# Mamba selective-scan block followed by a top-2 mixture-of-experts layer

A Trainium2 kernel in raw Bass, and a series of changes to it. Each change is traced through the code, then its result is given.

The kernel cuts 8 sequences of 1024 tokens into 16 chunks of 512 and runs one instruction stream per engine, ordered only by hand-written semaphores. `steps` software-pipelines the work: in step `q` the engines scan chunk `q` in 16 units, run the normalisation, projections, convolution and softplus of chunk `q + 1`, and run the output projection, router and experts of chunk `q - 1`. The sync engine issues all loads and stores, including bounces through DRAM that replicate the scan operands over partitions. Many SBUF buffers alternate by chunk, unit, channel or expert parity, and PSUM is split into `fr`, `mo` and `yps`, each used as two alternating halves. Chunks with `pq == 0` start a sequence from a zero state and save their final states in `carry` for the chunk that follows.

## The inputs

The reference program's inputs, by name, type and shape:

~~~text
L0_attn_x: float32 [8, 1024, 256]
L0_attn_ln_g: float32 [256]
L0_attn_ln_b: float32 [256]
L0_attn_W_in: float32 [1024, 256]
L0_attn_conv_w: float32 [512, 4]
L0_attn_conv_b: float32 [512]
L0_attn_W_xp: float32 [48, 512]
L0_attn_W_dt: float32 [512, 16]
L0_attn_b_dt: float32 [512]
L0_attn_A_log: float32 [512, 16]
L0_attn_D: float32 [512]
L0_attn_W_out: float32 [256, 512]
L0_ffn_router_w: float32 [256, 8]
L0_ffn_router_b: float32 [8]
L0_ffn_we_gate: float32 [8, 256, 256]
L0_ffn_we_up: float32 [8, 256, 256]
L0_ffn_we_down: float32 [8, 256, 256]
~~~

## The kernel

This version passes the check below.

~~~python
from contextlib import ExitStack
import numpy as np
import concourse.bass as bass
from concourse import mybir
F32 = mybir.dt.float32
U32 = mybir.dt.uint32
ALU = mybir.AluOpType
ACT = mybir.ActivationFunctionType
P = 128
BATCH, SEQ, DM = 8, 1024, 256
DI, NS, TAPS, RANK = 512, 16, 4, 16
NE = 8
T = 512
NQ = BATCH * SEQ // T
NT = T // P
DC = DM // P
CC = DI // P
R = 4
G = NS // R
J = P // 32
UN = CC * G
EPS = 1e-5
FT_X, FT_U, FT_Z, FT_XD, FT_DT = 0, DC, DC + CC, DC + 2 * CC, DC + 2 * CC + 1
FT = FT_DT + CC
TP_O, TP_A, TP_B, TP_E = 0, 1, 2, 3
EXPERT_PIECES = []
for _e in range(NE):
    EXPERT_PIECES += [("gu", _e, 0), ("gu", _e, 1)]
    if _e:
        EXPERT_PIECES.append(("down", _e - 1, 0))
EXPERT_PIECES.append(("down", NE - 1, 0))
TP = TP_E + len(EXPERT_PIECES)
RELEASE = []
for _k in range(TP):
    _who = "act" if _k == TP_A or (_k >= TP_E and EXPERT_PIECES[_k - TP_E][0] == "down") else "dve"
    RELEASE.append((_who, sum(r[0] == _who for r in RELEASE) + 1))
REL_N = {w: sum(r[0] == w for r in RELEASE) for w in ("act", "dve")}
DOWN_AT = {p[1]: TP_E + k for k, p in enumerate(EXPERT_PIECES) if p[0] == "down"}
def mamba_moe(nc, x, w_in, w_xp, w_dt, w_out, w_moe, chan, a_log, ln_gb, r_w, r_b, consts, out):
    with ExitStack() as ctx:
        def sb(name, shape, dt=F32):
            return ctx.enter_context(nc.sbuf_tensor(name, shape, dt))
        def sem(name):
            return ctx.enter_context(nc.semaphore(name))
        w_in_s = sb("w_in_s", [P, DC, 2 * DI])
        w_xp_s = sb("w_xp_s", [P, CC, RANK + 2 * NS])
        w_dt_s = sb("w_dt_s", [P, DI])
        w_out_s = sb("w_out_s", [P, CC, DM])
        chan_s = sb("chan_s", [P, CC, TAPS + 3])
        a_s = sb("a_s", [P, UN, J])
        ln_s = sb("ln_s", [P, 2, DC])
        rw_s = sb("rw_s", [P, DC, NE])
        rb_s = sb("rb_s", [P, NE])
        const_s = sb("const_s", [P, P + 32 + NE])
        ident = const_s[:, 0:P]
        sumsel = const_s[:, P:P + 32]
        iota = const_s[:, P + 32:P + 32 + NE]
        nhalf = sb("nhalf", [P, NT])
        eps = sb("eps", [P, NT])
        w_e = sb("w_e", [P, 2, DC * 2 * DM + 2 * DM])
        xin = sb("xin", [P, NT, DM])
        xs = sb("xs", [P, 2, NT, DM])
        xn = sb("xn", [P, NT, DM])
        xnT = sb("xnT", [P, DC, T])
        stats = sb("stats", [P, 2, NT, 6])
        mv = sb("mv", [P, 2, NT, 2])
        rst = sb("rst", [P, 2, NT, 4])
        ubuf = sb("ubuf", [P, 2, T + TAPS - 1])
        halo = sb("halo", [P, CC, TAPS - 1])
        uc = sb("uc", [P, 2, CC, T])
        sz = sb("sz", [P, 2, CC, T])
        xd = sb("xd", [P, T])
        t_e = sb("t_e", [P, T])
        t_r = sb("t_r", [P, T])
        t_m = sb("t_m", [P, T])
        dtb = sb("dtb", [P, 2, T])
        dtub = sb("dtub", [P, 2, T])
        b_bc = sb("b_bc", [P, G, T])
        c_bc = sb("c_bc", [P, G, T])
        rep_dt = sb("rep_dt", [P, 2, J, T])
        rep_dtu = sb("rep_dtu", [P, 2, J, T])
        dA = sb("dA", [P, 2, J, T])
        dBu = sb("dBu", [P, 2, J, T])
        carry = sb("carry", [P, UN, J])
        x2 = sb("x2", [P, NT, DM])
        xf = sb("xf", [P, NT, DM])
        xfT = sb("xfT", [P, DC, T])
        lg = sb("lg", [P, NT, NE])
        mx = sb("mx", [P, NT, 8])
        ix = sb("ix", [P, NT, 8], U32)
        ixf = sb("ixf", [P, NT, 2])
        gap = sb("gap", [P, NT, 4])
        wts = sb("wts", [P, 2, NT, NE])
        th = sb("th", [P, 2, T])
        hT = sb("hT", [P, 2, 2, T])
        fr = ctx.enter_context(nc.psum_tensor("fr", [P, 2, 512], F32))
        mo = ctx.enter_context(nc.psum_tensor("mo", [P, 2, 2, 512], F32))
        yps = ctx.enter_context(nc.psum_tensor("yps", [P, 2, 512], F32))
        bc_d = nc.dram_tensor("bc_d", (2 * NS, T), F32, kind="Internal").ap()
        dt_d = nc.dram_tensor("dt_d", (2, 2, CC, P, T), F32, kind="Internal").ap()
        s_w = sem("s_w")
        s_init = sem("s_init")
        s_a = sem("s_a")
        s_x = sem("s_x")
        s_xs = sem("s_xs")
        s_bn = sem("s_bn")
        s_agg = sem("s_agg")
        s_mv = sem("s_mv")
        s_rs = sem("s_rs")
        s_pow = sem("s_pow")
        s_y = sem("s_y")
        s_xn = sem("s_xn")
        s_fr = sem("s_fr")
        s_fra = sem("s_fra")
        s_frd = sem("s_frd")
        s_xnT = sem("s_xnT")
        s_u = sem("s_u")
        s_tap = sem("s_tap")
        s_conv = sem("s_conv")
        s_uc = sem("s_uc")
        s_sz = sem("s_sz")
        s_xd = sem("s_xd")
        s_bcw = sem("s_bcw")
        s_abs = sem("s_abs")
        s_e = sem("s_e")
        s_l = sem("s_l")
        s_m = sem("s_m")
        s_sp = sem("s_sp")
        s_dt = sem("s_dt")
        s_dtw = [sem(f"s_dtw{i}") for i in range(2)]
        s_bc = [sem(f"s_bc{g}") for g in range(G)]
        s_rdt = [sem(f"s_rdt{i}") for i in range(2)]
        s_rdtu = [sem(f"s_rdtu{i}") for i in range(2)]
        s_exp = sem("s_exp")
        s_dbu = sem("s_dbu")
        s_scan = sem("s_scan")
        s_carry = sem("s_carry")
        s_hc = sem("s_hc")
        s_ymm = sem("s_ymm")
        s_yd = sem("s_yd")
        s_yg = sem("s_yg")
        s_mo = sem("s_mo")
        s_moa = sem("s_moa")
        s_mod = sem("s_mod")
        s_x2 = sem("s_x2")
        s_mv2 = sem("s_mv2")
        s_pow2 = sem("s_pow2")
        s_rs2 = sem("s_rs2")
        s_xf = sem("s_xf")
        s_xfT = sem("s_xfT")
        s_lg = sem("s_lg")
        s_gap = sem("s_gap")
        s_ge = sem("s_ge")
        s_wts = sem("s_wts")
        s_th = sem("s_th")
        s_ga = sem("s_ga")
        s_h = sem("s_h")
        s_sc = sem("s_sc")
        s_acc = sem("s_acc")
        s_we = [sem(f"s_we{i}") for i in range(2)]
        s_out = sem("s_out")
        LG = 9
        x_v = x.rearrange("b (h i p) d -> (b h) p i d", h=SEQ // T, p=P)
        out_v = out.rearrange("b (h i p) d -> (b h) p i d", h=SEQ // T, p=P)
        def chunk(v, q):
            return v[q] if isinstance(q, int) else v[bass.ds(q, 1)].rearrange("a p i d -> p (a i) d")
        def wait(eng, s, value):
            if isinstance(value, int) and value <= 0:
                return
            eng.wait_ge(s, value)
        def counts(eng, *values):
            return [v if isinstance(v, int) else eng.snap(eng.to_reg(v), min_val=0, max_val=1 << 15) for v in values]
        def steps(eng, step):
            step(0, 0, True, False)
            step(1, 1, True, True)
            with eng.Fori(0, (NQ - 4) // 2) as i:
                step(i * 2 + 2, 0, True, True)
                step(i * 2 + 3, 1, True, True)
            step(NQ - 2, 0, True, True)
            step(NQ - 1, 1, False, True)
            step(NQ, 0, None, True)
        def pieces(n):
            lo, hi = max(0, 2 * (n - 3)), min(len(EXPERT_PIECES), 2 * (n - 2))
            return range(lo, hi) if n >= 3 else range(0)
        block = ctx.enter_context(nc.Block())
        @block.sync
        def _(sp):
            for dst, src in ((w_in_s, w_in), (w_xp_s, w_xp), (w_dt_s, w_dt), (w_out_s, w_out), (chan_s, chan),
                             (a_s, a_log), (ln_s, ln_gb), (rw_s, r_w), (rb_s, r_b), (const_s, consts)):
                sp.dma_start(dst[:], src).then_inc(s_w, 16)
            def number(q):
                return q if isinstance(q, int) else sp.snap(q, min_val=0, max_val=NQ - 1)
            def load_x(q):
                at = number(q)
                wait(sp, s_xs, q)
                sp.dma_start(xin[:], chunk(x_v, at)).then_inc(s_x, 16)
            def store_bc(q):
                wait(sp, s_xd, q + 1)
                sp.dma_start(bc_d, xd[RANK:RANK + 2 * NS, :]).then_inc(s_bcw, 16)
            def load_bc(q, g):
                stored, used = counts(sp, 16 * q + 16, UN * q - G + g + 1)
                wait(sp, s_bcw, stored)
                wait(sp, s_dbu, used)
                wait(sp, s_hc, used)
                for dst, row in ((b_bc, 0), (c_bc, NS)):
                    for r in range(R):
                        src = bc_d[row + R * g + r:row + R * g + r + 1, :].to_broadcast([32, T])
                        sp.dma_start(dst[32 * r:32 * r + 32, g, :], src).then_inc(s_bc[g], 16)
            def store_dt(q, pq, c):
                wait(sp, s_dt, CC * q + c + 1)
                sp.dma_start(dt_d[pq, 0, c], dtb[:, c % 2, :]).then_inc(s_dtw[c % 2], 16)
                sp.dma_start(dt_d[pq, 1, c], dtub[:, c % 2, :]).then_inc(s_dtw[c % 2], 16)
            def load_rep(q, pq, c):
                stored, used = counts(sp, 32 * (2 * q + c // 2 + 1), G * (CC * q + c - 1))
                wait(sp, s_dtw[c % 2], stored)
                wait(sp, s_exp, used)
                wait(sp, s_dbu, used)
                for k, (dst, s) in enumerate(((rep_dt, s_rdt), (rep_dtu, s_rdtu))):
                    src = dt_d[pq, k, c].rearrange("(j d) t -> d j t", j=J)
                    for r in range(R):
                        sp.dma_start(dst[32 * r:32 * r + 32, c % 2], src).then_inc(s[c % 2], 16)
            def load_expert(q, e):
                wait(sp, s_mo, TP * (q if e >= 2 else q - 1) + DOWN_AT[(e - 2) % NE] + 1)
                sp.dma_start(w_e[:, e % 2, :], w_moe[e]).then_inc(s_we[e % 2], 16)
            def step(q, pq, front, tail):
                scan = front is not None
                if scan:
                    load_rep(q, pq, 1)
                if front:
                    load_x(q + 1)
                for n in range(UN):
                    if scan and n == 4:
                        load_rep(q, pq, 2)
                    if scan and n == 8:
                        load_rep(q, pq, 3)
                    if front and n == 9:
                        store_bc(q + 1)
                    if front and n in (10, 11, 12, 13):
                        store_dt(q + 1, 1 - pq, n - 10)
                    if front and n == 13:
                        load_rep(q + 1, 1 - pq, 0)
                    if front and n >= 13:
                        load_bc(q + 1, n - 13)
                    if tail:
                        for k in pieces(n):
                            kind, e, _ = EXPERT_PIECES[k]
                            if kind == "down" and e + 2 < NE:
                                load_expert(q - 1, e + 2)
                if front:
                    load_bc(q + 1, G - 1)
                if tail:
                    at = number(q - 1)
                    wait(sp, s_acc, NE * (q - 1) + NE)
                    sp.dma_start(chunk(out_v, at), x2[:]).then_inc(s_out, 16)
                if scan:
                    load_expert(q, 0)
                    load_expert(q, 1)
            load_x(0)
            store_bc(0)
            for g in range(G):
                load_bc(0, g)
            for c in range(CC):
                store_dt(0, 0, c)
            load_rep(0, 0, 0)
            steps(sp, step)
            sp.wait_ge(s_out, 16 * NQ)
        @block.tensor
        def _(pe):
            pe.wait_ge(s_w, 160)
            pe.wait_ge(s_init, 2)
            def front_tile(q, pq, k):
                wait(pe, s_fra, FT * q + k - 1)
                j = (k - 2) % FT
                if j >= FT_DT:
                    wait(pe, s_frd, CC * (q if k >= 2 else q - 1) + j - FT_DT + 1)
                return fr[:, (FT * pq + k) % 2, :]
            def transpose_x(q, pq):
                for c in range(DC):
                    dst = front_tile(q, pq, FT_X + c)
                    wait(pe, s_xn, q + 1)
                    for i in range(NT):
                        last = pe.transpose(dst[:, i * P:(i + 1) * P], xn[:, i, c * P:(c + 1) * P], ident)
                    last.then_inc(s_fr, 1)
            def in_proj(q, pq, k, ch):
                dst = front_tile(q, pq, k)
                wait(pe, s_xnT, DC * (q + 1))
                for c in range(DC):
                    last = pe.matmul(dst, w_in_s[:, c, ch * P:(ch + 1) * P], xnT[:, c, :], start=c == 0, stop=c == DC - 1)
                last.then_inc(s_fr, 1)
            def x_proj(q, pq):
                dst = front_tile(q, pq, FT_XD)
                wait(pe, s_uc, CC * (q + 1))
                for c in range(CC):
                    last = pe.matmul(dst[0:RANK + 2 * NS, :], w_xp_s[:, c, :], uc[:, pq, c, :], start=c == 0, stop=c == CC - 1)
                last.then_inc(s_fr, 1)
            def dt_proj(q, pq, c):
                dst = front_tile(q, pq, FT_DT + c)
                wait(pe, s_xd, q + 1)
                pe.matmul(dst, w_dt_s[:, c * P:(c + 1) * P], xd[:], start=True, stop=True).then_inc(s_fr, 1)
            def unit(q, n):
                c, g = n // G, n % G
                if g == 0:
                    wait(pe, s_yg, CC * q + c - 1)
                wait(pe, s_hc, UN * q + n + 1)
                for j in range(J):
                    last = pe.matmul(yps[32 * j:32 * j + 32, c % 2, :], sumsel, dA[:, n % 2, j, :],
                                     start=g == 0, stop=g == G - 1)
                last.then_inc(s_ymm, 1)
            def tail_pair(q, pq, k):
                who, count = RELEASE[(k - 2) % TP]
                wait(pe, s_moa if who == "act" else s_mod, REL_N[who] * (q if k >= 2 else q - 1) + count)
                return mo[:, (TP * pq + k) % 2]
            def out_proj(q, pq):
                dst = tail_pair(q, pq, TP_O).rearrange("p a (b d) -> p (a b) d", d=DM)
                wait(pe, s_yg, CC * (q + 1))
                for i in range(NT):
                    for c in range(CC):
                        last = pe.matmul(dst[:, i, :], sz[:, pq, c, i * P:(i + 1) * P], w_out_s[:, c, :],
                                         start=c == 0, stop=c == CC - 1)
                last.then_inc(s_mo, 1)
            def transpose_xf(q, pq):
                dst = tail_pair(q, pq, TP_A)
                wait(pe, s_xf, q + 1)
                for c in range(DC):
                    for i in range(NT):
                        last = pe.transpose(dst[:, c, i * P:(i + 1) * P], xf[:, i, c * P:(c + 1) * P], ident)
                last.then_inc(s_mo, 1)
            def router(q, pq):
                dst = tail_pair(q, pq, TP_B)
                wait(pe, s_xfT, q + 1)
                for i in range(NT):
                    for c in range(DC):
                        last = pe.matmul(dst[:, 0, i * NE:(i + 1) * NE], xfT[:, c, i * P:(i + 1) * P], rw_s[:, c, :],
                                         start=c == 0, stop=c == DC - 1)
                last.then_inc(s_mo, 1)
            def expert(q, pq, k):
                kind, e, f = EXPERT_PIECES[k]
                dst = tail_pair(q, pq, TP_E + k)
                w = w_e[:, e % 2, :]
                if kind == "gu":
                    wait(pe, s_we[e % 2], 16 * ((NE // 2) * q + e // 2 + 1))
                    for a in range(2):
                        for c in range(DC):
                            col = c * 2 * DM + a * DM + f * P
                            last = pe.matmul(dst[:, a, :], w[:, col:col + P], xfT[:, c, :], start=c == 0, stop=c == DC - 1)
                else:
                    wait(pe, s_h, 2 * (NE * q + e + 1))
                    rows = dst.rearrange("p a (b d) -> p (a b) d", d=DM)
                    for i in range(NT):
                        for f in range(2):
                            col = 2 * DC * DM + f * DM
                            last = pe.matmul(rows[:, i, :], hT[:, e % 2, f, i * P:(i + 1) * P], w[:, col:col + DM],
                                             start=f == 0, stop=f == 1)
                last.then_inc(s_mo, 1)
            def front_slot(q, pq, n):
                if n == 3:
                    transpose_x(q, pq)
                if n in (4, 5):
                    for c in (2 * n - 8, 2 * n - 7):
                        in_proj(q, pq, FT_U + c, c)
                if n == 7:
                    for c in range(CC):
                        in_proj(q, pq, FT_Z + c, CC + c)
                if n == 8:
                    x_proj(q, pq)
                if n in (9, 10, 11, 12):
                    dt_proj(q, pq, n - 9)
            def step(q, pq, front, tail):
                scan = front is not None
                for n in range(UN):
                    if tail:
                        if n == 0:
                            out_proj(q - 1, 1 - pq)
                        if n == 1:
                            transpose_xf(q - 1, 1 - pq)
                        if n == 2:
                            router(q - 1, 1 - pq)
                        for k in pieces(n):
                            expert(q - 1, 1 - pq, k)
                    if front:
                        front_slot(q + 1, 1 - pq, n)
                    if scan and n:
                        unit(q, n - 1)
                if scan:
                    unit(q, UN - 1)
            for n in range(UN):
                front_slot(0, 0, n)
            steps(pe, step)
        @block.scalar
        def _(act):
            act.wait_ge(s_w, 160)
            act.activation(a_s[:], a_s[:], ACT.Exp).then_inc(s_a, 1)
            act.wait_ge(s_a, 1)
            act.activation(a_s[:], a_s[:], ACT.Copy, scale=-1.0).then_inc(s_a, 1)
            act.wait_ge(s_a, 2)
            def take_x(q, pq):
                for c in range(DC):
                    wait(act, s_fr, FT * q + FT_X + c + 1)
                    act.activation(xnT[:, c, :], fr[:, (FT * pq + FT_X + c) % 2, :], ACT.Identity,
                                   scale=ln_s[:, 0, c:c + 1], bias=ln_s[:, 1, c:c + 1]).then_inc(s_xnT, 1)
                    act.wait_ge(s_xnT, DC * q + c + 1)
                    act.sem_inc(s_fra, 1)
            def take_u(q, pq, c):
                wait(act, s_fr, FT * q + FT_U + c + 1)
                wait(act, s_conv, CC * q + c - 1)
                act.activation(ubuf[:, c % 2, TAPS - 1:], fr[:, (FT * pq + FT_U + c) % 2, :], ACT.Copy).then_inc(s_u, 1)
                act.wait_ge(s_u, CC * q + c + 1)
                act.sem_inc(s_fra, 1)
            def silus(q, pq):
                for c in range(CC):
                    wait(act, s_conv, CC * q + c + 1)
                    act.activation(uc[:, pq, c, :], uc[:, pq, c, :], ACT.Silu, bias=chan_s[:, c, TAPS:TAPS + 1]).then_inc(s_uc, 1)
                for c in range(CC):
                    wait(act, s_fr, FT * q + FT_Z + c + 1)
                    act.activation(sz[:, pq, c, :], fr[:, (FT * pq + FT_Z + c) % 2, :], ACT.Silu).then_inc(s_sz, 1)
                    act.wait_ge(s_sz, CC * q + c + 1)
                    act.sem_inc(s_fra, 1)
            def take_xd(q, pq):
                wait(act, s_fr, FT * q + FT_XD + 1)
                wait(act, s_bcw, 16 * q)
                n = RANK + 2 * NS
                act.activation(xd[0:n, :], fr[0:n, (FT * pq + FT_XD) % 2, :], ACT.Copy).then_inc(s_xd, 1)
                act.wait_ge(s_xd, q + 1)
                act.sem_inc(s_fra, 1)
            def softplus(q, pq, c):
                v = CC * q + c
                wait(act, s_fr, FT * q + FT_DT + c + 1)
                wait(act, s_dt, v)
                act.activation(t_e[:], fr[:, (FT * pq + FT_DT + c) % 2, :], ACT.Abs,
                               bias=chan_s[:, c, TAPS + 1:TAPS + 2]).then_inc(s_abs, 1)
                act.wait_ge(s_abs, v + 1)
                act.sem_inc(s_fra, 1)
                act.activation(t_e[:], t_e[:], ACT.Exp, scale=-1.0).then_inc(s_e, 1)
                act.wait_ge(s_e, v + 1)
                wait(act, s_dtw[c % 2], 32 * (2 * q + c // 2))
                act.activation(dtb[:, c % 2, :], t_e[:], ACT.Ln, bias=1.0).then_inc(s_l, 1)
            def unit(q, n):
                c = n // G
                if n % G == 0:
                    wait(act, s_rdt[c % 2], 64 * (2 * q + c // 2 + 1))
                wait(act, s_ymm, UN * q + n - 1)
                for j in range(J):
                    last = act.activation(dA[:, n % 2, j, :], rep_dt[:, c % 2, j, :], ACT.Exp, scale=a_s[:, n, j:j + 1])
                last.then_inc(s_exp, 1)
            def take_xf(q, pq):
                wait(act, s_mo, TP * q + TP_A + 1)
                act.activation(xfT[:], mo[:, (TP * pq + TP_A) % 2], ACT.Copy).then_inc(s_xfT, 1)
                act.wait_ge(s_xfT, q + 1)
                act.sem_inc(s_moa, 1)
            def gap_exp(q):
                wait(act, s_gap, q + 1)
                act.activation(gap[:, :, 1], gap[:, :, 0], ACT.Exp).then_inc(s_ge, 1)
            def expert(q, pq, k):
                kind, e, f = EXPERT_PIECES[k]
                wait(act, s_mo, TP * q + TP_E + k + 1)
                src = mo[:, (TP * pq + TP_E + k) % 2]
                if kind == "gu":
                    wait(act, s_h, 2 * (NE * q + e) + f - 1)
                    act.activation(th[:, f, :], src[:, 0, :], ACT.Tanh, scale=0.5).then_inc(s_th, 1)
                else:
                    wait(act, s_acc, NE * q + e)
                    if e == 0:
                        wait(act, s_wts, q + 1)
                    rows = src.rearrange("p a (b d) -> p (a b) d", d=DM)
                    for i in range(NT):
                        last = act.activation(xf[:, i, :], rows[:, i, :], ACT.Copy, scale=wts[:, 1, i, e:e + 1])
                    last.then_inc(s_sc, 1)
                    act.wait_ge(s_sc, NE * q + e + 1)
                    act.sem_inc(s_moa, 1)
            def front_slot(q, pq, n):
                if n == 3:
                    take_x(q, pq)
                if n in (4, 5):
                    for c in (2 * n - 8, 2 * n - 7):
                        take_u(q, pq, c)
                if n == 7:
                    silus(q, pq)
                if n == 8:
                    take_xd(q, pq)
                if n in (9, 10, 11, 12):
                    softplus(q, pq, n - 9)
            def step(q, pq, front, tail):
                scan = front is not None
                for n in range(UN):
                    if tail:
                        if n == 1:
                            take_xf(q - 1, 1 - pq)
                        if n == 2:
                            gap_exp(q - 1)
                        for k in pieces(n):
                            expert(q - 1, 1 - pq, k)
                    if front:
                        front_slot(q + 1, 1 - pq, n)
                    if scan:
                        unit(q, n)
            for n in range(UN):
                front_slot(0, 0, n)
            steps(act, step)
        @block.vector
        def _(dve):
            dve.wait_ge(s_w, 160)
            def moments(k, src, done, bn):
                for i in range(NT):
                    last = dve.bn_stats(stats[:, k, i, :], src[:, i, :])
                last.then_inc(s_bn, 1)
                dve.wait_ge(s_bn, bn)
                dve.sem_inc(s_agg, 1)
                for i in range(NT):
                    last = dve.bn_aggr(mv[:, k, i, :], stats[:, k, i, :])
                last.then_inc(done, 1)
            def norm_x(q, pq):
                wait(dve, s_rs, q + 1)
                wait(dve, s_fr, FT * (q - 1) + FT_X + DC)
                for i in range(NT):
                    last = dve.tensor_scalar(xn[:, i, :], xin[:, i, :], mv[:, 0, i, 0:1], rst[:, 0, i, 1:2], ALU.subtract, ALU.mult)
                last.then_inc(s_y, 1)
                dve.wait_ge(s_y, q + 1)
                dve.tensor_tensor(xs[:, pq], xin[:], xn[:], ALU.add).then_inc(s_xs, 1)
                dve.wait_ge(s_xs, q + 1)
                for i in range(NT):
                    last = dve.tensor_scalar(xn[:, i, :], xn[:, i, :], rst[:, 0, i, 3:4], None, ALU.mult)
                last.then_inc(s_xn, 1)
            def conv(q, pq, c):
                v = CC * q + c
                ub, dst = ubuf[:, c % 2, :], uc[:, pq, c, :]
                wait(dve, s_conv, v - 1)
                if pq == 0:
                    dve.memset(ub[:, 0:TAPS - 1], 0.0).then_inc(s_tap, 1)
                else:
                    dve.tensor_copy(ub[:, 0:TAPS - 1], halo[:, c, :]).then_inc(s_tap, 1)
                dve.wait_ge(s_tap, 4 * v + 1)
                wait(dve, s_u, v + 1)
                dve.tensor_scalar(dst, ub[:, 0:T], chan_s[:, c, 0:1], None, ALU.mult).then_inc(s_tap, 1)
                for k in range(1, TAPS):
                    dve.wait_ge(s_tap, 4 * v + 1 + k)
                    ins = dve.scalar_tensor_tensor(dst, ub[:, k:k + T], chan_s[:, c, k:k + 1], dst, ALU.mult, ALU.add)
                    if k < TAPS - 1:
                        ins.then_inc(s_tap, 1)
                dve.tensor_copy(halo[:, c, :], ub[:, T:T + TAPS - 1]).then_inc(s_conv, 1)
            def softplus(q, pq, c):
                v = CC * q + c
                wait(dve, s_abs, v + 1)
                wait(dve, s_dt, v)
                dve.tensor_scalar(t_m[:], fr[:, (FT * pq + FT_DT + c) % 2, :], chan_s[:, c, TAPS + 1:TAPS + 2], 0.0,
                                  ALU.add, ALU.max).then_inc(s_frd, 1)
                wait(dve, s_e, v + 1)
                dve.tensor_scalar(t_r[:], t_e[:], 1.0, 1.0, ALU.add, ALU.subtract).then_inc(s_m, 1)
            def unit(q, pq, n):
                c, g = n // G, n % G
                if c == 0:
                    wait(dve, s_bc[g], 128 * (q + 1))
                wait(dve, s_exp, UN * q + n + 1)
                wait(dve, s_dbu, UN * q + n + 1)
                for j in range(J):
                    init = 0.0 if pq == 0 else carry[:, n, j:j + 1]
                    last = dve.tensor_tensor_scan(dA[:, n % 2, j, :], dA[:, n % 2, j, :], dBu[:, n % 2, j, :], init,
                                                  ALU.mult, ALU.add)
                last.then_inc(s_scan, 1)
                dve.wait_ge(s_scan, UN * q + n + 1)
                if pq == 0:
                    dve.tensor_copy(carry[:, n, :], dA[:, n % 2, :, T - 1]).then_inc(s_carry, 1)
                    dve.wait_ge(s_carry, UN // 2 * q + n + 1)
                dve.tensor_tensor(dA[:, n % 2], dA[:, n % 2], c_bc[:, g, :].unsqueeze(1).to_broadcast([P, J, T]),
                                  ALU.mult).then_inc(s_hc, 1)
            def gated(q, pq, c):
                wait(dve, s_ymm, UN * q + G * (c + 1))
                wait(dve, s_uc, CC * q + c + 1)
                dve.scalar_tensor_tensor(uc[:, pq, c, :], uc[:, pq, c, :], chan_s[:, c, TAPS + 2:TAPS + 3], yps[:, c % 2, :],
                                         ALU.mult, ALU.add).then_inc(s_yd, 1)
                dve.wait_ge(s_yd, CC * q + c + 1)
                wait(dve, s_sz, CC * q + c + 1)
                dve.tensor_tensor(sz[:, pq, c, :], uc[:, pq, c, :], sz[:, pq, c, :], ALU.mult).then_inc(s_yg, 1)
            def residual(q, pq):
                wait(dve, s_mo, TP * q + TP_O + 1)
                wait(dve, s_out, 16 * q)
                rows = mo[:, (TP * pq + TP_O) % 2].rearrange("p a (b d) -> p (a b) d", d=DM)
                dve.tensor_tensor(x2[:], rows, xs[:, pq], ALU.add).then_inc(s_x2, 1)
                dve.wait_ge(s_x2, q + 1)
                dve.sem_inc(s_mod, 1)
            def norm_x2(q):
                wait(dve, s_rs2, q + 1)
                for i in range(NT):
                    last = dve.tensor_scalar(xf[:, i, :], x2[:, i, :], mv[:, 1, i, 0:1], rst[:, 1, i, 1:2], ALU.subtract, ALU.mult)
                last.then_inc(s_xf, 1)
            def route(q, pq):
                link = [LG * q]
                def then(ins):
                    ins.then_inc(s_lg, 1)
                    link[0] = link[0] + 1
                    dve.wait_ge(s_lg, link[0])
                wait(dve, s_mo, TP * q + TP_B + 1)
                src = mo[:, (TP * pq + TP_B) % 2, 0, 0:NT * NE].rearrange("p (i e) -> p i e", e=NE)
                then(dve.tensor_tensor(lg[:], src, rb_s[:].unsqueeze(1).to_broadcast([P, NT, NE]), ALU.add))
                dve.sem_inc(s_mod, 1)
                for i in range(NT):
                    last = dve.max(mx[:, i, :], lg[:, i, :])
                then(last)
                dve.tensor_tensor(gap[:, :, 0], mx[:, :, 1], mx[:, :, 0], ALU.subtract).then_inc(s_gap, 1)
                for i in range(NT):
                    last = dve.max_index(ix[:, i, :], mx[:, i, :], lg[:, i, :])
                then(last)
                then(dve.tensor_copy(ixf[:], ix[:, :, 0:2]))
                wait(dve, s_ge, q + 1)
                then(dve.tensor_scalar(gap[:, :, 2], gap[:, :, 1], 1.0, 2.0, ALU.add, ALU.mult))
                then(dve.reciprocal(gap[:, :, 2], gap[:, :, 2]))
                then(dve.tensor_tensor(gap[:, :, 3], gap[:, :, 2], gap[:, :, 1], ALU.mult))
                for i in range(NT):
                    for s in range(2):
                        last = dve.tensor_scalar(wts[:, s, i, :], iota, ixf[:, i, s:s + 1], gap[:, i, 2 + s:3 + s],
                                                 ALU.is_equal, ALU.mult)
                then(last)
                then(dve.tensor_copy(ixf[:], ix[:, :, 0:2]))
                dve.tensor_tensor(wts[:, 1], wts[:, 0], wts[:, 1], ALU.add).then_inc(s_wts, 1)
            def expert(q, pq, k):
                kind, e, f = EXPERT_PIECES[k]
                if kind == "down":
                    return
                v = 2 * (NE * q + e) + f + 1
                src = mo[:, (TP * pq + TP_E + k) % 2]
                wait(dve, s_th, v)
                dve.scalar_tensor_tensor(th[:, f, :], th[:, f, :], 1.0, src[:, 0, :], ALU.add, ALU.mult).then_inc(s_ga, 1)
                dve.wait_ge(s_ga, v)
                dve.tensor_tensor(hT[:, e % 2, f, :], th[:, f, :], src[:, 1, :], ALU.mult).then_inc(s_h, 1)
                dve.wait_ge(s_h, v)
                dve.sem_inc(s_mod, 1)
            def front_slot(q, pq, n, tails):
                if n == 1:
                    wait(dve, s_x, 16 * (q + 1))
                    moments(0, xin, s_mv, q + tails + 1)
                if n == 2:
                    norm_x(q, pq)
                if n in (4, 5):
                    for c in (2 * n - 8, 2 * n - 7):
                        conv(q, pq, c)
                if n in (9, 10, 11, 12):
                    softplus(q, pq, n - 9)
            def step(q, pq, front, tail):
                scan = front is not None
                for n in range(UN):
                    if tail:
                        if n == 0:
                            residual(q - 1, 1 - pq)
                            moments(1, x2, s_mv2, (q + q + 1 if front is not None else 2 * NQ))
                        if n == 1:
                            norm_x2(q - 1)
                        if n == 2:
                            route(q - 1, 1 - pq)
                        for k in pieces(n):
                            expert(q - 1, 1 - pq, k)
                    if front:
                        front_slot(q + 1, 1 - pq, n, q)
                    if scan:
                        unit(q, pq, n)
                        if n % G == 0 and n:
                            gated(q, pq, n // G - 1)
                if scan:
                    gated(q, pq, CC - 1)
            for n in range(UN):
                front_slot(0, 0, n, 0)
            steps(dve, step)
        @block.gpsimd
        def _(pool):
            pool.memset(xd[:], 0.0).then_inc(s_init, 1)
            pool.memset(nhalf[:], -0.5).then_inc(s_init, 1)
            pool.memset(eps[:], EPS).then_inc(s_init, 1)
            pool.wait_ge(s_init, 3)
            def deviation(k, q, mvs, done):
                wait(pool, mvs, q + 1)
                base = (2 * q if k == 0 else 0)
                s = s_pow if k == 0 else s_pow2
                n = 5 if k == 0 else 1
                pool.tensor_tensor(rst[:, k, :, 0], mv[:, k, :, 1], eps[:], ALU.add).then_inc(s, 1)
                pool.wait_ge(s, n * q + 1)
                ins = pool.tensor_tensor(rst[:, k, :, 1], rst[:, k, :, 0], nhalf[:], ALU.pow)
                if k == 1:
                    ins.then_inc(done, 1)
                    return
                ins.then_inc(s, 1)
                pool.wait_ge(s, n * q + 2)
                pool.tensor_tensor(rst[:, k, :, 2], rst[:, k, :, 1], rst[:, k, :, 1], ALU.mult).then_inc(s, 1)
                pool.wait_ge(s, n * q + 3)
                pool.tensor_tensor(rst[:, k, :, 2], rst[:, k, :, 2], mv[:, k, :, 1], ALU.mult).then_inc(s, 1)
                pool.wait_ge(s, n * q + 4)
                pool.tensor_tensor(rst[:, k, :, 2], rst[:, k, :, 2], eps[:], ALU.add).then_inc(s, 1)
                pool.wait_ge(s, n * q + 5)
                pool.tensor_tensor(rst[:, k, :, 3], rst[:, k, :, 2], nhalf[:], ALU.pow).then_inc(done, 1)
            def softplus(q, pq, c):
                v = CC * q + c
                wait(pool, s_m, v + 1)
                pool.tensor_tensor(t_r[:], t_e[:], t_r[:], ALU.subtract).then_inc(s_sp, 1)
                wait(pool, s_l, v + 1)
                pool.wait_ge(s_sp, 3 * v + 1)
                pool.tensor_tensor(t_r[:], t_r[:], dtb[:, c % 2, :], ALU.add).then_inc(s_sp, 1)
                pool.wait_ge(s_sp, 3 * v + 2)
                pool.tensor_tensor(dtb[:, c % 2, :], t_r[:], t_m[:], ALU.add).then_inc(s_sp, 1)
                pool.wait_ge(s_sp, 3 * v + 3)
                wait(pool, s_uc, v + 1)
                pool.tensor_tensor(dtub[:, c % 2, :], dtb[:, c % 2, :], uc[:, pq, c, :], ALU.mult).then_inc(s_dt, 1)
            def unit(q, n):
                c, g = n // G, n % G
                if g == 0:
                    wait(pool, s_rdtu[c % 2], 64 * (2 * q + c // 2 + 1))
                if c == 0:
                    wait(pool, s_bc[g], 128 * (q + 1))
                wait(pool, s_scan, UN * q + n - 1)
                pool.tensor_tensor(dBu[:, n % 2], rep_dtu[:, c % 2], b_bc[:, g, :].unsqueeze(1).to_broadcast([P, J, T]),
                                   ALU.mult).then_inc(s_dbu, 1)
            def add_expert(q, e):
                wait(pool, s_sc, NE * q + e + 1)
                if e:
                    wait(pool, s_acc, NE * q + e)
                pool.tensor_tensor(x2[:], x2[:], xf[:], ALU.add).then_inc(s_acc, 1)
            def step(q, pq, front, tail):
                scan = front is not None
                for n in range(UN):
                    if tail:
                        if n == 0:
                            deviation(1, q - 1, s_mv2, s_rs2)
                        for k in pieces(n):
                            if EXPERT_PIECES[k][0] == "down":
                                add_expert(q - 1, EXPERT_PIECES[k][1])
                    if front:
                        if n == 1:
                            deviation(0, q + 1, s_mv, s_rs)
                        if n in (9, 10, 11, 12):
                            softplus(q + 1, 1 - pq, n - 9)
                    if scan:
                        unit(q, n)
            deviation(0, 0, s_mv, s_rs)
            for c in range(CC):
                softplus(0, 0, c)
            steps(pool, step)
def program(nc, args):
    mamba_moe(nc, *args)
def kernel(**inputs):
    import concourse.bacc as bacc
    from concourse.bass_utils import run_bass_kernel_spmd
    i = {k[3:]: np.asarray(v) for k, v in inputs.items()}
    def rows(a, k):
        return a.reshape(k, P, -1).transpose(1, 0, 2)
    def cols(a, k):
        return a.reshape(k, P).T
    w_dt = np.zeros((P, DI), np.float32)
    w_dt[:RANK] = i["attn_W_dt"].T
    chan = np.concatenate([rows(i["attn_conv_w"], CC)] + [cols(i[n], CC)[:, :, None] for n in
                          ("attn_conv_b", "attn_b_dt", "attn_D")], axis=2)
    a_log = i["attn_A_log"].reshape(CC, J, 32, G, R).transpose(4, 2, 0, 3, 1).reshape(P, UN, J)
    moe = np.concatenate(
        [np.concatenate([i["ffn_we_gate"], i["ffn_we_up"]], axis=2).reshape(NE, DC, P, 2 * DM).transpose(0, 2, 1, 3).reshape(NE, P, -1),
         i["ffn_we_down"].reshape(NE, DC, P, DM).transpose(0, 2, 1, 3).reshape(NE, P, -1)], axis=2)
    lane = np.arange(P)
    consts = np.concatenate([np.eye(P), lane[:, None] % 32 == np.arange(32)[None, :],
                             np.tile(np.arange(NE), (P, 1))], axis=1).astype(np.float32)
    arrays = {
        "x": i["attn_x"],
        "w_in": rows(i["attn_W_in"].T, DC),
        "w_xp": rows(i["attn_W_xp"].T, CC),
        "w_dt": w_dt,
        "w_out": rows(i["attn_W_out"].T, CC),
        "w_moe": moe,
        "chan": chan,
        "a_log": a_log,
        "ln_gb": np.stack([cols(i["attn_ln_g"], DC), cols(i["attn_ln_b"], DC)], axis=1),
        "r_w": rows(i["ffn_router_w"], DC),
        "r_b": np.broadcast_to(i["ffn_router_b"], (P, NE)),
        "consts": consts,
    }
    arrays = {k: np.ascontiguousarray(v) for k, v in arrays.items()}
    nc = bacc.Bacc("TRN2", target_bir_lowering=False, num_devices=1)
    args = [nc.dram_tensor(f"in_{k}", a.shape, mybir.dt.from_np(a.dtype), kind="ExternalInput").ap()
            for k, a in arrays.items()]
    args.append(nc.dram_tensor("out_0", (BATCH, SEQ, DM), F32, kind="ExternalOutput").ap())
    order = ["x", "w_in", "w_xp", "w_dt", "w_out", "w_moe", "chan", "a_log", "ln_gb", "r_w", "r_b", "consts"]
    assert list(arrays) == order
    program(nc, args)
    r = run_bass_kernel_spmd(nc, [{f"in_{k}": a for k, a in arrays.items()}], core_ids=[0])
    return r.results[0]["out_0"]
~~~

## The check

Each version is built for the chip and then run in the instruction-level simulator with its race detector on. The run must end, and the outputs must be finite and agree with the reference within bounds. A version can fail by a data race (a PSUM bank conflict among them), a semaphore race, a deadlock, NaN or inf, wrong values, a read of memory that it has not written, or a refusal by the build. The simulator fills memory that was never written with NaN and refuses most reads of bytes that still belong to an earlier tile.

## Change 1, to the kernel above

~~~diff
--- before.py
+++ after.py
@@ -134,7 +134,6 @@
         s_exp = sem("s_exp")
         s_dbu = sem("s_dbu")
         s_scan = sem("s_scan")
-        s_carry = sem("s_carry")
         s_hc = sem("s_hc")
         s_ymm = sem("s_ymm")
         s_yd = sem("s_yd")
@@ -523,7 +522,6 @@
             def conv(q, pq, c):
                 v = CC * q + c
                 ub, dst = ubuf[:, c % 2, :], uc[:, pq, c, :]
-                wait(dve, s_conv, v - 1)
                 if pq == 0:
                     dve.memset(ub[:, 0:TAPS - 1], 0.0).then_inc(s_tap, 1)
                 else:
@@ -539,7 +537,7 @@
                 dve.tensor_copy(halo[:, c, :], ub[:, T:T + TAPS - 1]).then_inc(s_conv, 1)
             def softplus(q, pq, c):
                 v = CC * q + c
-                wait(dve, s_abs, v + 1)
+                wait(dve, s_fr, FT * q + FT_DT + c + 1)
                 wait(dve, s_dt, v)
                 dve.tensor_scalar(t_m[:], fr[:, (FT * pq + FT_DT + c) % 2, :], chan_s[:, c, TAPS + 1:TAPS + 2], 0.0,
                                   ALU.add, ALU.max).then_inc(s_frd, 1)
@@ -558,8 +556,7 @@
                 last.then_inc(s_scan, 1)
                 dve.wait_ge(s_scan, UN * q + n + 1)
                 if pq == 0:
-                    dve.tensor_copy(carry[:, n, :], dA[:, n % 2, :, T - 1]).then_inc(s_carry, 1)
-                    dve.wait_ge(s_carry, UN // 2 * q + n + 1)
+                    dve.tensor_copy(carry[:, n, :], dA[:, n % 2, :, T - 1])
                 dve.tensor_tensor(dA[:, n % 2], dA[:, n % 2], c_bc[:, g, :].unsqueeze(1).to_broadcast([P, J, T]),
                                   ALU.mult).then_inc(s_hc, 1)
             def gated(q, pq, c):
~~~

The change makes `softplus` on the vector engine wait on `s_fr` instead of `s_abs`, drops the `s_conv` wait in `conv`, and removes `s_carry` with its increment and wait. Two things are to be checked: whether the scalar and vector reads of one `fr` bank in `softplus` stay legal together, and whether the `carry` copy reads `dA` before the in-place multiply overwrites it.

Each slice of `fr` holds 512 fp32 values per partition, which is one 2 KiB PSUM bank. For chunk 0 and `c = 0`, `FT_DT` is 11, so both engines address slice 1 on 128 partitions. The scalar engine waits for `s_fr` at 12 and runs `ACT.Abs` on that bank. The vector engine now waits for the same 12 and runs `tensor_scalar` on it. Both waits on `s_dt` have value 0, which `wait` skips. One increment from `dt_proj` releases both reads, and no semaphore orders them. The Trainium skill ("PSUM — Partial Sum Buffer") states that two engines on one bank and quadrant collide even when both read, and that colliding readers mostly get wrong data.

In `unit`, the copy into `carry` reads column `T - 1` of `dA` and the multiply rewrites that half with no wait between them, a second fault. It is met later: the first `unit` waits for `s_exp`, raised by the scalar engine only after its prologue `softplus` calls.

Verdict: it fails with a data race.

Result: the version failed with a data race.

~~~text
PsumBankConflict: PSUM bank conflict (core 0): Activation READ(fr) and the earlier DVE READ(fr) both use PSUM bank 1, partitions 0-31, and nothing orders them: the earlier instruction is DVE instruction #42 and engine Activation is only synchronized with DVE instructions through #41. Two engines may not access one 2048-byte PSUM bank within the same 32-partition quadrant at the same time, reads included and whether or not their bytes overlap (here partitions 0-127 on DVE and 0-127 on Activation): the bank is one single-ported RAM per partition and the hardware does not arbitrate. On trn2 the NEFF runs to completion and NRT reports TRAINIUM_NC_ERROR_TYPE_PSUM_COLLISION (NRT_EXEC_COMPLETED_WITH_ERR, code 1004), a colliding read can return corrupted data and a colliding Activation or DVE write is mostly dropped; measured for every pairing of a PE write, an Activation read or write and a DVE read or write in one block, clean across quadrants and across banks. Order the two with a semaphore wait, or put them on different banks. (neuron-cc's scheduler fences such pairs, in a pass concourse does not run; Tile serializes the accesses to each PSUM bank.)
[cut]
~~~

## Change 2, to the kernel above

~~~diff
--- before.py
+++ after.py
@@ -211,10 +211,9 @@
                 sp.dma_start(dt_d[pq, 0, c], dtb[:, c % 2, :]).then_inc(s_dtw[c % 2], 16)
                 sp.dma_start(dt_d[pq, 1, c], dtub[:, c % 2, :]).then_inc(s_dtw[c % 2], 16)
             def load_rep(q, pq, c):
-                stored, used = counts(sp, 32 * (2 * q + c // 2 + 1), G * (CC * q + c - 1))
-                wait(sp, s_dtw[c % 2], stored)
-                wait(sp, s_exp, used)
-                wait(sp, s_dbu, used)
+                wait(sp, s_dtw[c % 2], 32 * (2 * q + c // 2 + 1))
+                wait(sp, s_exp, G * (CC * q + c - 1))
+                wait(sp, s_dbu, G * (CC * q + c - 1))
                 for k, (dst, s) in enumerate(((rep_dt, s_rdt), (rep_dtu, s_rdtu))):
                     src = dt_d[pq, k, c].rearrange("(j d) t -> d j t", j=J)
                     for r in range(R):
@@ -249,9 +248,8 @@
                 if front:
                     load_bc(q + 1, G - 1)
                 if tail:
-                    at = number(q - 1)
                     wait(sp, s_acc, NE * (q - 1) + NE)
-                    sp.dma_start(chunk(out_v, at), x2[:]).then_inc(s_out, 16)
+                    sp.dma_start(chunk(out_v, q - 1), x2[:]).then_inc(s_out, 16)
                 if scan:
                     load_expert(q, 0)
                     load_expert(q, 1)
@@ -504,7 +502,6 @@
                     last = dve.bn_stats(stats[:, k, i, :], src[:, i, :])
                 last.then_inc(s_bn, 1)
                 dve.wait_ge(s_bn, bn)
-                dve.sem_inc(s_agg, 1)
                 for i in range(NT):
                     last = dve.bn_aggr(mv[:, k, i, :], stats[:, k, i, :])
                 last.then_inc(done, 1)
@@ -523,7 +520,6 @@
             def conv(q, pq, c):
                 v = CC * q + c
                 ub, dst = ubuf[:, c % 2, :], uc[:, pq, c, :]
-                wait(dve, s_conv, v - 1)
                 if pq == 0:
                     dve.memset(ub[:, 0:TAPS - 1], 0.0).then_inc(s_tap, 1)
                 else:
@@ -558,8 +554,7 @@
                 last.then_inc(s_scan, 1)
                 dve.wait_ge(s_scan, UN * q + n + 1)
                 if pq == 0:
-                    dve.tensor_copy(carry[:, n, :], dA[:, n % 2, :, T - 1]).then_inc(s_carry, 1)
-                    dve.wait_ge(s_carry, UN // 2 * q + n + 1)
+                    dve.tensor_copy(carry[:, n, :], dA[:, n % 2, :, T - 1])
                 dve.tensor_tensor(dA[:, n % 2], dA[:, n % 2], c_bc[:, g, :].unsqueeze(1).to_broadcast([P, J, T]),
                                   ALU.mult).then_inc(s_hc, 1)
             def gated(q, pq, c):
@@ -662,8 +657,7 @@
         def _(pool):
             pool.memset(xd[:], 0.0).then_inc(s_init, 1)
             pool.memset(nhalf[:], -0.5).then_inc(s_init, 1)
-            pool.memset(eps[:], EPS).then_inc(s_init, 1)
-            pool.wait_ge(s_init, 3)
+            pool.wait_ge(s_init, 2)
             def deviation(k, q, mvs, done):
                 wait(pool, mvs, q + 1)
                 base = (2 * q if k == 0 else 0)
~~~

The change drops the snapped counts of `load_rep` and the snapped store index in the sync block, the `s_agg` increment, the `s_conv` wait in `conv`, the `s_carry` increment and wait, and the `eps` memset. Two things are to be checked: whether `eps` holds `EPS` whenever `deviation` reads it, and whether the `carry` copy reads `dA` before the in-place multiply overwrites it.

`eps` is allocated by `eps = sb("eps", [P, NT])`, and in the version it starts from its only writer is `pool.memset(eps[:], EPS)`. With that line gone, no instruction writes it. The Pool engine passes `s_init` at 2 after the memsets of `xd` and `nhalf`, then calls `deviation(0, 0, s_mv, s_rs)`. Once `moments` raises `s_mv` to 1, the first `pool.tensor_tensor` there takes `eps[:]` as its second input, 128 by 4 elements that nothing has filled. The read of unwritten memory happens in the prologue, and no wait can cover it because `eps` has no producer.

In `unit`, the copy of column `T - 1` of `dA` into `carry` and the multiply over the same half have no wait between them, so the multiply's write is unordered against the copy's read. This second fault comes later: `norm_x` for chunk 0 waits for `s_rs` at 1, which only the end of that `deviation` call raises, and the first `unit` follows `norm_x` on the vector engine.

Verdict: it reads memory that it has not written, or goes out of bounds.

Result: the version read memory that it had not written, or went out of bounds.

~~~text
RuntimeError: Attempt to read data for sbuf tensor eps (id: 17) accessed memory that's uninitialized
~~~

## Change 3, to the kernel above

~~~diff
--- before.py
+++ after.py
@@ -558,8 +558,7 @@
                 last.then_inc(s_scan, 1)
                 dve.wait_ge(s_scan, UN * q + n + 1)
                 if pq == 0:
-                    dve.tensor_copy(carry[:, n, :], dA[:, n % 2, :, T - 1]).then_inc(s_carry, 1)
-                    dve.wait_ge(s_carry, UN // 2 * q + n + 1)
+                    dve.tensor_copy(carry[:, n, :], dA[:, n % 2, :, T - 1])
                 dve.tensor_tensor(dA[:, n % 2], dA[:, n % 2], c_bc[:, g, :].unsqueeze(1).to_broadcast([P, J, T]),
                                   ALU.mult).then_inc(s_hc, 1)
             def gated(q, pq, c):
~~~

The change removes the `s_carry` increment from the copy into `carry` in the vector engine's `unit`, along with the wait that followed it. Two things are to be checked: whether the copy has read column `T - 1` of `dA` before the multiply by `c_bc` overwrites it, and whether `carry` has landed before the next step's `tensor_tensor_scan` takes it as `init`.

Unit 0 of step 0 runs with `pq == 0`. After its scan, `dve.wait_ge(s_scan, UN * q + n + 1)` waits for 1. The copy then reads elements 511, 1023, 1535 and 2047 of `dA[:, 0]`, one for each of the `J = 4` rows, and raises no semaphore. The next instruction, the `ALU.mult` by `c_bc`, writes all 2048 elements of that half. The last value awaited covers the scan and nothing after it. The Trainium skill ("VectorE: DVE Perf Modes") calls the DRAIN between two operations a start-to-start gap, and says that an operation that is not held starts earlier. The multiply's write to `dA` is therefore unordered against the copy's read.

`carry[:, n, :]` is next read as `init` sixteen units later. In between, the multiply behind the copy raises `s_hc`, the tensor engine waits for that before raising `s_ymm`, and `gated` waits for `s_ymm`. That place holds, but the race on `dA` already stands in the first unit.

Verdict: it fails with a data race.

Result: the version failed with a data race.

~~~text
RaceCondition: Single-core race (core 0)
WRITE(dA) without proper synchronization with prior op READ(dA) which is DVE instruction #54, but this WRITE is only synchronized with DVE instructions through #53.
Prior Instruction I-5872 : DVE TensorCopy wait:S[s_scan]>=1 out=[dt.float32@carry_set:[[64, 128], [1, 4]]] in=[dt.float32@dA_set+511:[[4096, 128], [512, 4]]] 
Current Instruction I-5873 : DVE TensorTensor out=[dt.float32@dA_set:[[4096, 128], [1, 2048]]] in=[dt.float32@dA_set:[[4096, 128], [1, 2048]], dt.float32@c_bc_set:[[2048, 128], [0, 4], [1, 512]]] op=AluOpType.mult  update:S[s_hc]++1
~~~

## Change 4, to the kernel above

~~~diff
--- before.py
+++ after.py
@@ -249,9 +249,8 @@
                 if front:
                     load_bc(q + 1, G - 1)
                 if tail:
-                    at = number(q - 1)
                     wait(sp, s_acc, NE * (q - 1) + NE)
-                    sp.dma_start(chunk(out_v, at), x2[:]).then_inc(s_out, 16)
+                    sp.dma_start(chunk(out_v, q - 1), x2[:]).then_inc(s_out, 16)
                 if scan:
                     load_expert(q, 0)
                     load_expert(q, 1)
@@ -504,7 +503,6 @@
                     last = dve.bn_stats(stats[:, k, i, :], src[:, i, :])
                 last.then_inc(s_bn, 1)
                 dve.wait_ge(s_bn, bn)
-                dve.sem_inc(s_agg, 1)
                 for i in range(NT):
                     last = dve.bn_aggr(mv[:, k, i, :], stats[:, k, i, :])
                 last.then_inc(done, 1)
@@ -523,7 +521,6 @@
             def conv(q, pq, c):
                 v = CC * q + c
                 ub, dst = ubuf[:, c % 2, :], uc[:, pq, c, :]
-                wait(dve, s_conv, v - 1)
                 if pq == 0:
                     dve.memset(ub[:, 0:TAPS - 1], 0.0).then_inc(s_tap, 1)
                 else:
~~~

The change passes `q - 1` straight to `chunk` for the output store, drops the `s_agg` increment in `moments`, and drops the `s_conv` wait at the top of `conv`. Two things are to be checked: whether the write to the first `TAPS - 1` columns of `ubuf` follows every earlier read of that half, and whether the unsnapped `q - 1` addresses the right rows of `out_v`.

`CC` is 4, so the `ubuf` half of convolution `v` was last used by `v - 2`. There, columns 0 to 2 are read by the `tensor_scalar` on `ub[:, 0:T]` and by taps 1 and 2. Tap 3 starts at column 3, and the `halo` copy reads columns 512 to 514. Before tap 3, `dve.wait_ge(s_tap, 4 * v + 1 + k)` awaits that convolution's fourth increment, made by tap 2, so every read of columns 0 to 2 has finished. The `halo` values read when `pq` is 1 come from `v - 4`. `take_u` for `v - 1` waits for `s_conv` at `v - 2`, and convolution `v - 1` waits for its `s_u`, so that copy is complete.

`Fori` makes 6 trips, so `q - 1` takes 1 to 12 there; the integer steps store rows 0, 13, 14 and 15. All 16 rows are stored once. `number` returns the value it is given, so `bass.ds` receives the same row number, now as an unsnapped loop-counter expression like the one in the neighbouring `s_acc` wait. `s_agg` is awaited nowhere, and `bn_aggr` still follows the `s_bn` wait.

Verdict: it passes the check.

Result: the version passed the check.

## Change 5, to the kernel above

~~~diff
--- before.py
+++ after.py
@@ -662,14 +662,13 @@
         def _(pool):
             pool.memset(xd[:], 0.0).then_inc(s_init, 1)
             pool.memset(nhalf[:], -0.5).then_inc(s_init, 1)
-            pool.memset(eps[:], EPS).then_inc(s_init, 1)
-            pool.wait_ge(s_init, 3)
+            pool.wait_ge(s_init, 2)
             def deviation(k, q, mvs, done):
                 wait(pool, mvs, q + 1)
                 base = (2 * q if k == 0 else 0)
                 s = s_pow if k == 0 else s_pow2
                 n = 5 if k == 0 else 1
-                pool.tensor_tensor(rst[:, k, :, 0], mv[:, k, :, 1], eps[:], ALU.add).then_inc(s, 1)
+                pool.tensor_scalar(rst[:, k, :, 0], mv[:, k, :, 1], EPS, 0.0, ALU.add, ALU.add).then_inc(s, 1)
                 pool.wait_ge(s, n * q + 1)
                 ins = pool.tensor_tensor(rst[:, k, :, 1], rst[:, k, :, 0], nhalf[:], ALU.pow)
                 if k == 1:
@@ -681,7 +680,7 @@
                 pool.wait_ge(s, n * q + 3)
                 pool.tensor_tensor(rst[:, k, :, 2], rst[:, k, :, 2], mv[:, k, :, 1], ALU.mult).then_inc(s, 1)
                 pool.wait_ge(s, n * q + 4)
-                pool.tensor_tensor(rst[:, k, :, 2], rst[:, k, :, 2], eps[:], ALU.add).then_inc(s, 1)
+                pool.tensor_scalar(rst[:, k, :, 2], rst[:, k, :, 2], EPS, 0.0, ALU.add, ALU.add).then_inc(s, 1)
                 pool.wait_ge(s, n * q + 5)
                 pool.tensor_tensor(rst[:, k, :, 3], rst[:, k, :, 2], nhalf[:], ALU.pow).then_inc(done, 1)
             def softplus(q, pq, c):
~~~

The change removes the `eps` memset, lowers the Pool engine's `s_init` wait to 2, and adds `EPS` in `deviation` through `tensor_scalar` immediates. Two things are to be checked: whether both Pool `tensor_scalar` calls build and give the sums `rst` held before, and whether a count of 2 on `s_init` covers `nhalf` and `xd` before their first use.

Both new calls compute `(in + EPS) + 0.0` over `[P, NT]` views in SBUF. The removed memset stored `EPS` in an fp32 tensor, and the immediate is the same constant. The first input is a variance and the second is a square times that variance, so each sum is positive and adding zero leaves it unchanged. The Trainium skill ("GPSIMD Engine Reference") lists one-input elementwise work at roughly line rate on this engine and bars PSUM operands, which these views are not. The second call works in place on matching elements. Both keep `.then_inc(s, 1)`, so the waits from `n * q + 1` to `n * q + 5` still match, and no read of `eps` remains.

`s_init` now receives exactly two increments, from the memsets of `xd` and `nhalf`, so a count of 2 means both are complete. The Pool engine waits for it before `deviation` reads `nhalf`. The tensor engine waits for 2 before any `x_proj`, and `take_xd` writes `xd` only after the `s_fr` increment of `x_proj`.

Verdict: it passes the check.

Result: the version passed the check.

## Change 6, to the kernel above

~~~diff
--- before.py
+++ after.py
@@ -134,7 +134,6 @@
         s_exp = sem("s_exp")
         s_dbu = sem("s_dbu")
         s_scan = sem("s_scan")
-        s_carry = sem("s_carry")
         s_hc = sem("s_hc")
         s_ymm = sem("s_ymm")
         s_yd = sem("s_yd")
@@ -523,7 +522,6 @@
             def conv(q, pq, c):
                 v = CC * q + c
                 ub, dst = ubuf[:, c % 2, :], uc[:, pq, c, :]
-                wait(dve, s_conv, v - 1)
                 if pq == 0:
                     dve.memset(ub[:, 0:TAPS - 1], 0.0).then_inc(s_tap, 1)
                 else:
@@ -558,8 +556,7 @@
                 last.then_inc(s_scan, 1)
                 dve.wait_ge(s_scan, UN * q + n + 1)
                 if pq == 0:
-                    dve.tensor_copy(carry[:, n, :], dA[:, n % 2, :, T - 1]).then_inc(s_carry, 1)
-                    dve.wait_ge(s_carry, UN // 2 * q + n + 1)
+                    dve.tensor_copy(carry[:, n, :], dA[:, n % 2, :, T - 1])
                 dve.tensor_tensor(dA[:, n % 2], dA[:, n % 2], c_bc[:, g, :].unsqueeze(1).to_broadcast([P, J, T]),
                                   ALU.mult).then_inc(s_hc, 1)
             def gated(q, pq, c):
~~~

The change removes the `s_carry` semaphore with its increment and wait in the vector engine's `unit`, and drops the `s_conv` wait at the top of `conv`. Two things are to be checked: whether the `carry` copy reads `dA` before the in-place multiply overwrites it, and whether `conv` refills the first columns of `ubuf` only after earlier reads of that half have finished.

Unit 0 of step 0 scans into `dA[:, 0]` and waits for `s_scan` at 1. The next instruction copies `dA[:, n % 2, :, T - 1]` into `carry[:, n, :]`, reading the last element of each of 4 rows of 512. It raises no semaphore, and nothing is awaited before the `ALU.mult` by `c_bc`, whose output is all 2048 elements of the same half. When the multiply issues, the work known to be complete ends with the scan. Its place behind the copy on the queue fixes the order of issue only. The write to `dA` is unordered against the copy's read, and `carry` is not guaranteed to hold the state before the multiply by `c_bc`.

In `conv`, columns 0 to 2 of a `ubuf` half are last read by tap 2 of the convolution two before. Tap 3 there is preceded by `dve.wait_ge(s_tap, 4 * v + 1 + k)`, which counts tap 2, and tap 3 and the `halo` copy start beyond column 2. That refill stays ordered; the race on `dA` decides.

Verdict: it fails with a data race.

Result: the version failed with a data race.

~~~text
RaceCondition: Single-core race (core 0)
WRITE(dA) without proper synchronization with prior op READ(dA) which is DVE instruction #54, but this WRITE is only synchronized with DVE instructions through #53.
Prior Instruction I-5870 : DVE TensorCopy wait:S[s_scan]>=1 out=[dt.float32@carry_set:[[64, 128], [1, 4]]] in=[dt.float32@dA_set+511:[[4096, 128], [512, 4]]] 
Current Instruction I-5871 : DVE TensorTensor out=[dt.float32@dA_set:[[4096, 128], [1, 2048]]] in=[dt.float32@dA_set:[[4096, 128], [1, 2048]], dt.float32@c_bc_set:[[2048, 128], [0, 4], [1, 512]]] op=AluOpType.mult  update:S[s_hc]++1
~~~
